# A change to a kernel

A Trainium2 kernel in raw Bass. Each change is traced through the code before it is run; then its result is given, and at the end why.

## The inputs

From the reference program:

~~~python
kernel_name = 'mk_seq_preln_d1_jaxref_r4_45ac32'
~~~

The reference program's inputs, by name, type and shape:

~~~text
L0_attn_x: float32 [2, 2048, 256]
L0_attn_W_B: float32 [16, 256]
L0_attn_W_C: float32 [16, 256]
L0_attn_W_dt1: float32 [64, 256]
L0_attn_W_dt2: float32 [256, 64]
L0_attn_b_dt2: float32 [256]
L0_attn_log_A: float32 [256, 16]
L0_attn_D_skip: float32 [256]
L0_ffn_Wr: float32 [256, 8]
L0_ffn_br: float32 [8]
L0_ffn_W1: float32 [8, 256, 1024]
L0_ffn_b1: float32 [8, 1024]
L0_ffn_W2: float32 [8, 1024, 256]
L0_ffn_b2: float32 [8, 256]
~~~

## The kernel

This version passes the check below. Parts that the changes do not touch are left out, as marked.

~~~python
from contextlib import ExitStack
from itertools import accumulate
import numpy as np
import concourse.bass as bass
from concourse import mybir
F32 = mybir.dt.float32
BF16 = mybir.dt.bfloat16
U32 = mybir.dt.uint32
ALU = mybir.AluOpType
ACT = mybir.ActivationFunctionType
AX = mybir.AxisListType
P = 128
B, T, D = 2, 2048, 256
# ... lines 14 to 17 left out
TC = 512
NC = T // TC
NQ = B * NC
# ... lines 21 to 27 left out
BATCHES = ((0, 4), (4, 7), (7, 8))
NT = NQ * TI
KEPT = [m // N % NC < NC - 1 for m in range(N * NQ)]
KEPT_POOL = [0, *accumulate(k and POOLED[KD * m] for m, k in enumerate(KEPT))]
KEPT_VECTOR = [0, *accumulate(k and not POOLED[KD * m] for m, k in enumerate(KEPT))]
POOL_PAIRS = [m for m in range(N * NQ) if POOLED[KD * m]]
HALF = P // 2
BAND = 2 * (HALF + 1)
NR, NA, NH, NHC, NCS, NW, NB = 3, 4, 8, 8, 3, 4, 6
CBD = 2 * N + R
CS = 32
MT = ROWS // P + E - 1
SURE = -(-(BATCHES[0][1] * TC - E * (P - 1)) // P)
HEAD = 12
LEVELS = BATCHES[0][1] * TI
CAP = ROWS // P
FAR = 1.0e6
EPS = 1e-5
SMALL = dict(ident=P, logA=KD * N, wr=KD * CS, umask=1, wcd=KD * CBD, wdt2=D, skip=D, band=TI * (HALF + 1), last=1,
             b1=E * KH, tri=P, e_less8=E, e_base=E, tok0=NT, j128=32, tile_no=MT, br=E)
OFF = {}
_at = 0
for _name, _w in SMALL.items():
    OFF[_name] = (_at, _at + _w)
    _at += _w
SW = _at
FIRST = ("xn0", "xn1", "bcd", "dt2_0", "brow", "dt2_1", "vlast")
FIRST_BANK = (1, 0, 1, 0, 1, 1, 0)
ODD = ("u01", "xn0", "bcd", "dt2_0", "dt2_1", "rank")
PARTS = ("bcd_a", "u_a")
UNEVACUATED = ("u01", "u23", "route", "rank", "lists", "turn") + PARTS
LATE = (("xnr0", NQ - 1), ("xnr1", NQ - 1), ("routeT", NQ - 1), ("route", NQ - 1), ("rank", NQ - 1), ("lists", 1))
def hops(q):
    if q + 1 < NQ:
        at = {1: [("cbt", q)], 2: [("xn0", q + 1)], 3: [("xn1", q + 1)], 4: [("bcd_a", q + 1)], 5: [("bcd", q + 1)],
              6: [("brow", q + 1)], 7: [("dt2_0", q + 1)], 10: [("dt2_1", q + 1), ("vlast", q + 1)], 13: [("u_a", q)],
              14: [("u01", q), ("u23", q)]}
        if q:
            at |= {8: [("xnr0", q - 1)], 9: [("xnr1", q - 1)], 11: [("routeT", q - 1)], 12: [("route", q - 1)]}
        if q == BATCHES[0][1] + 1:
            at |= {0: [("rank", BATCHES[0][1] - 1)]}
# ... lines 69 to 77 stand in the diff
for _hop in ([(name, 0) for name in FIRST] + [x for q in range(NQ) for _, some in sorted(hops(q).items()) for x in some if x[0] not in PARTS]
             + list(TAIL)):
    _name, _q = _hop
    HOP[_hop] = len(HOP)
    BANK[_hop] = 2 if _hop in LATE else int(_name in ODD) if len(BANK) >= len(FIRST) else FIRST_BANK[len(BANK)]
    BEFORE[_hop], _on[BANK[_hop]] = _on[BANK[_hop]], _hop
    if _name in ("dt2_0", "dt2_1"):
        READ[_hop] = ("dt", KD * _q + int(_name[-1]) + 1)
    elif _name == "route":
        READ[_hop] = ("lg", _q + 1)
    elif _name == "lists":
        READ[_hop] = ("ids", _q + 1)
    elif _name == "turn":
        READ[_hop] = ("xT", 2)
    elif _name == "rank":
        READ[_hop] = ("slot", [b for _, b in BATCHES].index(_q + 1) + 1)
    else:
        _by = "freev" if _name in ("u01", "u23") else "free"
        _read[_by] += 1
        READ[_hop] = (_by, _read[_by])
def wait(eng, sem, value):
    if not (isinstance(value, int) and value <= 0):
        eng.wait_ge(sem, value)
def place(g):
    q, j = divmod(g, ITEMS)
    return q, j // 4 * 2 + j % 2, j // 2 % 2
def halves_of(rows, tile):
    for r in range(2):
        a = r * TC // 2
        yield (rows[a:a + TC // 2, :].rearrange("(i c) d -> c i d", c=HALF),
               tile[HALF * r:HALF * (r + 1)])
def by_tile(ap):
    return ap.rearrange("p (r i c) -> p i r c", r=2, c=HALF)
def by_time(ap):
    return ap.rearrange("p (i r c) -> p r i c", r=2, c=HALF)
def in_tiles(ap):
    return ap.rearrange("p (r i c) -> p r i c", r=2, c=HALF)
def last_use(c):
    q, n = divmod(c, N)
# ... lines 117 to 123 left out
def wait_alone(eng, sem, value, met):
    value = value if isinstance(value, int) else eng.to_reg(value)
# ... lines 126 to 135 left out
def build(nc, x, small, w1, w2, b2, out):
    with ExitStack() as ctx:
# ... lines 138 to 146 left out
        lists = nc.dram_tensor("lists", [E * ROWS, 1], F32, kind="Internal").ap()
# ... lines 148 to 223 left out
        runs = [stx[:, 0:E * (LEVELS + 1)]] + [sb(f"run{a}", [P, E * ((b - a) * TI + 1)])[:, :]
                                               for a, b in BATCHES[1:]]
# ... lines 226 to 317 left out
        s_lists = sem("lists_loaded")
# ... lines 319 to 341 left out
        def _(eng):
# ... lines 343 to 389 left out
            def load_lists(i):
                eng.wait_ge(s_scat, 16 * TI * (BATCHES[0][1], NQ)[i])
                if i:
                    wait_read(eng, "lists", i - 1)
                eng.dma_start(lists_in.rearrange("p (a c) -> p a c", c=P),
                              lists.rearrange("(a p c) o -> p a (c o)", p=P, c=P)).then_inc(s_lists, 16)
# ... lines 396 to 434 left out
        def _(eng):
# ... lines 436 to 477 left out
            def row_products(q, b):
# ... lines 479 to 483 left out
                eng.tensor_tensor(blast[:, :], brow[b][:, TI - 1, N:2 * N], col("last").to_broadcast([P, N]), ALU.mult)\
# ... lines 485 to 505 left out
            def enlist(batch, tiles):
                wait_alone(eng, s_slot, batch + 1, s_pconst)
                for k in tiles:
                    eng.indirect_dma_start(
                        out=lists, out_offset=bass.IndirectOffsetOnAxis(ap=slotu[:, k:k + 1], axis=0),
                        in_=col("tok0", k, k + 1), in_offset=None).then_inc(s_scat, 16)
            def emit(q):
                b, first, last = q % B, q == 0, q == NQ - 1
                for n in range(N):
# ... lines 515 to 525 left out
                    if n == 9 and not last:
# ... lines 527 to 529 left out
                    if q == NQ - 3 and n > 4 and n % 2:
                        enlist(0, ((n - 5) // 2,))
                    if q == NQ - 2 and n % 2:
                        enlist(0, ((n + 11) // 2,))
                    if last and n < 2:
                        enlist(0, (n + 14,))
                    if last and 8 <= n < 11:
                        gather(n - 8, n - 8, 0)
                        b1_copy(n - 8, n - 8)
            def gather(t, u, r):
                if isinstance(t, int) and t in (0, SURE):
                    eng.wait_ge(s_ids, 1 if t == 0 else 2)
                    eng.wait_ge(s_store, 32 * (BATCHES[0][1] if t == 0 else NQ))
                listed = BATCHES[0][1] * TC if isinstance(t, int) and t < SURE else ROWS
                c = eng.value_load(tile_cu[0:1, bass.ds(t, 1)], min_val=0, max_val=E * CAP)
                wait(eng, s_yo, t - 3)
                eng.tensor_copy(gcol[u][:, :], ids[:, bass.ds(c, 1)]).then_inc(s_gcol, 1)
                wait_alone(eng, s_gcol, t + 1, s_pconst)
                eng.indirect_dma_start(
                    out=mrow[u], out_offset=None, in_=token_rows[0:listed, :],
                    in_offset=bass.IndirectOffsetOnAxis(ap=gcol[u][:, :], axis=0),
                    bounds_check=listed - 1, oob_is_err=False).then_inc(s_row[u], 16)
            def b1_copy(t, u):
                wait(eng, s_g, t - 3)
                e = eng.value_load(tile_eu[0:1, bass.ds(t, 1)], min_val=0, max_val=E - 1)
                eng.tensor_copy(b1c[u][:, :], sm[:, bass.ds(e * KH + OFF["b1"][0], KH)]).then_inc(s_b1, 1)
            def put(t, u):
                wait_alone(eng, s_yo, t + 1, s_pconst)
                eng.indirect_dma_start(
                    out=outrows, out_offset=bass.IndirectOffsetOnAxis(ap=ocol[u][:, :], axis=0),
                    in_=yo[u], in_offset=None,
                    bounds_check=ROWS - 1, oob_is_err=False).then_inc(s_out[u], 16)
            rstd(0, 1)
            eng.tensor_tensor(sg0[:, :], ve[0][:, :], rs[0][:, :], ALU.mult).then_inc(s_sg, 1)
            row_products(0, 0)
            for pair in range(2):
                make_band(pair)
            start_ahead()
            for q in range(NQ):
                emit(q)
            make_hc(ITEMS * NQ - 1)
            eng.wait_ge(s_hcp, POOL_BEFORE[-1])
            def step(t, u, r):
                if not (isinstance(t, int) and t + 3 >= MT):
                    gather(t + 3, (u + 3) % 4, r + (u + 3) // 4)
# ... lines 575 to 586 stand in the diff
                eng.wait_ge(s_out[u], 16 * ((MT - u + 3) // 4))
        @block.scalar
        def _(eng):
            eng.preload_act_table_set("natural_log_exp_and_others")
            eng.wait_ge(s_small, 16)
            eng.activation(negA[:, :], col("logA"), ACT.Exp).then_inc(s_Ae, 1)
            def evac(name, q):
                b, source = q % B, spot(name, q)
                eng.wait_ge(s_full, HOP[name, q] + 1)
                if name in ("xn0", "xn1"):
                    eng.activation(xnT[int(name[-1])], source[:, :], ACT.Copy).then_inc(s_free, 1)
                elif name == "bcd":
                    wait(eng, s_crow, 32 * q)
                    eng.activation(bcd[0:CBD, :], source[0:CBD, :], ACT.Copy).then_inc(s_free, 1)
                elif name == "brow":
                    eng.activation(brow[b], source[:, 0:TI * 2 * N].rearrange("p (i n) -> p i n", n=2 * N),
                                   ACT.Copy).then_inc(s_free, 1)
                elif name in ("dt2_0", "dt2_1"):
                    h = int(name[-1])
                    eng.activation(mag[:, h * TC:(h + 1) * TC], source[:, :], ACT.Abs).then_inc(s_pab, 1)
                elif name == "vlast":
                    eng.activation(vlast[b][:, :], source[:, 0:KD * N], ACT.Copy).then_inc(s_free, 1)
                elif name == "cbt":
                    eng.activation(cbt, source[:, 0:P], ACT.Copy).then_inc(s_free, 1)
                elif name == "routeT":
                    eng.activation(routed, source[:, 0:P], ACT.Copy).then_inc(s_free, 1)
                elif name in ("xnr0", "xnr1"):
                    eng.activation(xnrT[int(name[-1])], source[:, :], ACT.Copy).then_inc(s_free, 1)
            def soft_exp(q, h):
                part = slice(h * TC, (h + 1) * TC)
                eng.wait_ge(s_pab, KD * q + h + 1)
                eng.activation(mag[:, part], mag[:, part], ACT.Exp, scale=-1.0).then_inc(s_pms, 1)
            def soft_log(q, h):
                part = slice(h * TC, (h + 1) * TC)
                eng.wait_ge(s_pms, KD * q + h + 1)
                eng.activation(mag[:, part], mag[:, part], ACT.Ln, bias=1.0).then_inc(s_pm, 1)
            def norm1(q, tiles, rs, nm):
                for i in tiles:
                    ins = eng.activation(xin[q % B][:, i, :], xin[q % B][:, i, :], ACT.Identity,
# ... lines 626 to 652 left out
            def emit(q):
                first, last, at = q == 0, q == NQ - 1, hops(q)
                for n in range(N):
# ... lines 656 to 661 left out
                    for hop in at.get(n - 1, ()):
                        if hop[0] not in UNEVACUATED:
                            evac(*hop)
                    if not last:
# ... lines 666 to 676 left out
                    if not first and n == (13 if last else 14):
                        softmax_exp(q - 1)
            def softmax_exp(q):
                eng.wait_ge(s_lg, q + 1)
                eng.activation(lg[:, q * TI:(q + 1) * TI, :], lg[:, q * TI:(q + 1) * TI, :], ACT.Exp).then_inc(s_pe, 1)
            eng.wait_ge(s_rs[0], 1)
            norm1(0, (2, 3), rs[0], nm[0])
            for name in FIRST:
                evac(name, 0)
                if name in ("dt2_0", "dt2_1"):
                    soft_exp(0, int(name[-1]))
                if name == "dt2_0":
                    soft_log(0, 0)
                if name == "dt2_1":
                    eng.wait_ge(s_const, 3)
                    exp_a(0)
                    soft_log(0, 1)
            exp_a(1)
            for q in range(NQ):
                emit(q)
            eng.wait_ge(s_ids, 1)
            eng.wait_ge(s_w, 16 * KD * E)
            eng.wait_ge(s_wv, ITEMS * (NQ - 1))
            e0 = eng.value_load(tile_eu[0:1, 0:1], min_val=0, max_val=E - 1)
            for h in range(KD):
                ins = eng.activation(w1c[0][h], w1_sb[:, h, bass.ds(e0 * H, H)], ACT.Copy)
            ins.then_inc(s_w1c0, 1)
            eng.preload_act_table_set("gelu_and_others")
            def gelus(t, u):
                eng.wait_ge(s_b1, t + 1)
                wait(eng, s_yp, t - 1)
                for j in range(KH):
                    if j % 4 == 0:
                        eng.wait_ge(s_hps, 2 * t + j // 4 + 1)
                    g = eng.activation(hT[u % 2][:, j * P:(j + 1) * P], hps[u % 2][:, j * P:(j + 1) * P],
                                       ACT.Gelu, bias=b1c[u][:, j:j + 1])
                g.then_inc(s_g, 1)
            def step(t, u, r):
# ... lines 715 to 724 stand in the diff
        @block.tensor
        def _(eng):
            def u_product(k, q):
                at = spot("u23" if k % 2 else "u01", q)[:, k // 2 * D:(k // 2 + 1) * D]
                return eng.matmul(at, cbt[CS * k:CS * k + N + 1, :], table_of_u[CS * k:CS * k + N + 1, :],
                                  start=True, stop=True)
            def fill(name, q):
                b = q % B
                if name == "u_a":
                    wait_read(eng, *BEFORE["u01", q])
                    wait_read(eng, *BEFORE["u23", q])
                    if q == NQ - 1:
                        eng.wait_ge(s_first, 1)
                    wait_read(eng, "cbt", q)
                    for k in range(2):
                        mm = u_product(k, q)
                    mm.then_inc(s_ua, 1)
                    return
                part_of = {"bcd_a": "bcd"}.get(name, name)
                to, before = spot(part_of, q), BEFORE[part_of, q]
                if before and name not in ("bcd", "u01", "u23"):
                    wait_read(eng, *before)
                if name == "xnr0" and q == NQ - 1:
                    eng.wait_ge(s_z, 2 * NQ)
                if name in ("xn0", "xn1"):
                    h = int(name[-1])
                    if q == 0:
                        eng.wait_ge(s_xnv, 1)
                    eng.wait_ge(s_xn, q + 1)
                    for i in range(TI):
                        mm = eng.transpose(to[:, i * P:(i + 1) * P], xin[b][:, i, h * P:(h + 1) * P], ident)
                elif name in ("bcd_a", "bcd"):
                    h = int(name == "bcd")
                    wait_read(eng, f"xn{h}", q)
                    mm = eng.matmul(to[0:CBD, :], col("wcd", h * CBD, (h + 1) * CBD), xnT[h],
                                    start=(h == 0), stop=(h == KD - 1))
                    if h == 0:
                        return
# ... lines 763 to 783 left out
                elif name in ("xnr0", "xnr1"):
# ... lines 785 to 788 left out
                elif name == "route":
                    wait_read(eng, "routeT", q)
                    mm = eng.transpose(to[:, 0:P], routed, ident)
                elif name == "routeT":
                    wait_read(eng, "xnr1", q)
# ... lines 794 to 797 left out
                elif name == "rank":
                    batch = READ[name, q][1] - 1
                    tiles = (q + 1 - BATCHES[batch][0]) * TI
# ... lines 801 to 805 left out
                elif name == "lists":
                    eng.wait_ge(s_lists, 16 * (q + 1))
                    for i in range(E * CAP // P):
                        mm = eng.transpose(to[:, i * P:(i + 1) * P], lists_in[:, i * P:(i + 1) * P], ident)
                elif name == "turn":
# ... lines 811 to 856 left out
            def emit(q):
                at = hops(q)
                for n in range(N):
                    m = N * q + n
                    for hop in at.get(n, ()):
                        fill(*hop)
# ... lines 863 to 876 left out
            for name in FIRST[:-1]:
                if name == "bcd":
                    fill("bcd_a", 0)
                fill(name, 0)
# ... lines 881 to 887 left out
            fill(FIRST[-1], 0)
            for q in range(NQ):
                emit(q)
            def turn_x(t, u, r):
                eng.wait_ge(s_row[u], 16 * (r + 1))
                if isinstance(t, int) and t == 2:
# ... lines 894 to 898 left out
            def hidden(t, u):
                if isinstance(t, int) and t < 2:
                    for g in range(ITEMS * NQ - NW + 2 * t, ITEMS * NQ - NW + 2 * t + 2):
                        if pooled(g):
                            eng.wait_ge(s_h, g + 1)
                        else:
                            eng.wait_ge(s_hc, vector_before(g) + 1)
                if isinstance(t, int) and t == 0:
                    eng.wait_ge(s_w1c0, 1)
                else:
                    eng.wait_ge(s_w1c, t)
                eng.wait_ge(s_xT, t + 1)
                wait(eng, s_g, t - 1)
                for j in range(KH):
                    for h in range(KD):
                        mm = eng.matmul(hps[u % 2][:, j * P:(j + 1) * P], w1c[u % 2][h][:, j * P:(j + 1) * P],
                                        xT[u % 2][:, h * P:(h + 1) * P],
                                        start=(h == 0), stop=(h == KD - 1))
                    if j % 4 == 3:
                        mm.then_inc(s_hps, 1)
            def outputs(t, u):
                if isinstance(t, int) and t == 0:
                    eng.wait_ge(s_w2a, 16 * 4)
                    eng.wait_ge(s_w2b, 16 * RINGS)
                if isinstance(t, int) and t == 1:
                    wait_read(eng, "rank", NQ - 2)
                e = eng.value_load(tile_eu[0:1, bass.ds(t, 1)], min_val=0, max_val=E - 1)
                eng.wait_ge(s_g, t + 1)
                wait(eng, s_ys, t - 1)
                for j in range(KH):
                    mm = eng.matmul(yps[u % 2][:, 0:D], hT[u % 2][:, j * P:(j + 1) * P],
                                    w2_sb[:, bass.ds(e * KH * D + j * D, D)],
                                    start=(j == 0), stop=(j == KH - 1))
                mm.then_inc(s_yp, 1)
            hidden(0, 0)
            for g in range(ITEMS * NQ - 4, ITEMS * NQ):
                add_y(g)
            def step(t, u, r):
                if not (isinstance(t, int) and t + 1 >= MT):
# ... lines 938 to 955 stand in the diff
        def _(eng):
            own = {"ln": 0, "rt": 0, "tab": 0}
            sems = {"ln": s_ln, "rt": s_rt, "tab": s_tab}
            def done(ins, kind):
                ins.then_inc(sems[kind], 1)
                own[kind] += 1
                eng.wait_ge(sems[kind], own[kind])
            def stats(which, i, src):
                eng.bn_stats(st[which][:, i * 6:(i + 1) * 6], src).then_inc(s_ln, 1)
                own["ln"] += 1
            def aggregate(which, count):
                wait(eng, (s_xn, s_xn2)[which], count)
                wait_alone(eng, s_ln, own["ln"], s_x)
                for i in range(TI):
                    ins = eng.bn_aggr(mv[which][:, i, :], st[which][:, i * 6:(i + 1) * 6])
                ins.then_inc(s_var[which], 1)
            def ln1_stats(q, tiles):
                eng.wait_ge(s_x, 32 * (q + 1))
                for i in tiles:
                    stats(0, i, xin[q % B][:, i, :])
            eng.memset(bcd[CBD:CBD + 1, :], 1.0).then_inc(s_ones, 1)
            ln1_stats(0, range(TI))
            aggregate(0, 0)
            eng.wait_ge(s_rs[0], 1)
            for i in range(2):
                ins = eng.tensor_scalar(xin[0][:, i, :], xin[0][:, i, :], rs[0][:, i:i + 1], nm[0][:, i:i + 1], ALU.mult,
                                        ALU.add)
            ins.then_inc(s_xnv, 1)
            eng.wait_ge(s_small, 16)
            eng.wait_ge(s_Ae, 1)
            done(eng.tensor_scalar(negA[:, :], negA[:, :], -1.0, None, ALU.mult), "tab")
            done(eng.tensor_scalar(invA[:, :], negA[:, :], 1e-8, None, ALU.add), "tab")
            eng.reciprocal(invA[:, :], invA[:, :]).then_inc(s_const, 1)
            eng.wait_ge(s_const, 1)
            eng.wait_ge(s_pconst, 6)
            eng.tensor_copy(invA4[:, :, :, 0:N], invA[:, :].rearrange("p (h n) -> p h n", h=KD).unsqueeze(2)
                            .to_broadcast([P, KD, TI, N])).then_inc(s_const, 1)
            eng.tensor_copy(tri_bf[:, :], col("tri")).then_inc(s_const, 1)
# ... lines 994 to 1028 left out
            def dt_add(q, h):
                eng.wait_ge(s_pm, KD * q + h + 1)
                part = slice(h * TC, (h + 1) * TC)
                eng.scalar_tensor_tensor(dts[q % B][:, part], spot(f"dt2_{h}", q)[:, :], 0.0, mag[:, part], ALU.max,
# ... lines 1033 to 1063 left out
            def logits(q):
                rows, mine = spot("route", q), lg[:, q * TI:(q + 1) * TI, :]
                top = rows[:, 256:256 + TI]
                eng.wait_ge(s_full, HOP["route", q] + 1)
                done(eng.tensor_tensor(mine, rows[:, 0:P].rearrange("p (i e) -> p i e", e=CS)[:, :, 0:E],
                                       col("br").unsqueeze(1).to_broadcast([P, TI, E]), ALU.add), "rt")
                done(eng.tensor_reduce(top, mine, AX.X, ALU.max), "rt")
                eng.tensor_tensor(mine, mine, top.unsqueeze(2).to_broadcast([P, TI, E]), ALU.subtract)\
                   .then_inc(s_lg, 1)
            def choose(batch, part):
                q0, q1 = BATCHES[batch]
                tiles = (q1 - q0) * TI
                mine = lg[:, q0 * TI:q1 * TI, :]
                free = scratch if batch + 1 < len(BATCHES) else YY[:, 800:1024]
                top = free[:, 0:tiles]
                found = free[:, 64:64 + tiles * E].rearrange("p (i e) -> p i e", e=E)
                less8 = col("e_less8").unsqueeze(1).to_broadcast([P, tiles, E])
                def over_e(ap):
                    return ap.unsqueeze(2).to_broadcast([P, tiles, E])
                if part == 0:
                    wait_read(eng, *(("u01", q1), ("u01", q1), ("route", NQ - 1))[batch])
                    eng.wait_ge(s_pe, q1)
                    done(eng.tensor_reduce(top, mine, AX.X, ALU.add), "rt")
                    done(eng.reciprocal(top, top), "rt")
                elif part == 1:
                    done(eng.tensor_tensor(mine, mine, over_e(top), ALU.mult), "rt")
                    done(eng.tensor_reduce(top, mine, AX.X, ALU.max), "rt")
                elif part == 2:
                    done(eng.tensor_tensor(found, mine, over_e(top), ALU.is_equal), "rt")
                    done(eng.tensor_tensor(found, found, less8, ALU.mult), "rt")
                else:
                    done(eng.tensor_reduce(top, found, AX.X, ALU.min), "rt")
                    eng.tensor_tensor(onehot[:, 0:tiles, :], over_e(top), less8, ALU.is_equal).then_inc(s_oh, 1)
            def place_tokens(batch, parts=(0, 1)):
                q0, q1 = BATCHES[batch]
                tiles = (q1 - q0) * TI
                ranks = spot("rank", q1 - 1)
                totals = ranks[:, 128:128 + (tiles + 1) * E].rearrange("p (e i) -> p e i", i=tiles + 1)
                slot = ranks[:, 0:tiles * E].rearrange("p (i e) -> p i e", e=E)
                slotf = ranks[:, 288:288 + tiles]
                before = col("e_base").unsqueeze(2) if batch == 0 else run[batch - 1][:, :, (q0 - BATCHES[batch - 1][0]) * TI:(q0 - BATCHES[batch - 1][0]) * TI + 1]
                if 0 in parts:
                    eng.wait_ge(s_full, HOP["rank", q1 - 1] + 1)
                    keep = z[1][:, 256:256 + E * (tiles + 1)]
                    done(eng.memset(keep, 1.0), "rt")
                    done(eng.memset(keep.rearrange("p (e k) -> p e k", e=E)[:, :, 0:1], 0.0), "rt")
                    done(eng.tensor_copy(totals[:, :, 0:1], before), "rt")
                    done(eng.tensor_tensor_scan(runs[batch], keep,
                                                ranks[:, 128:128 + (tiles + 1) * E], 0.0, ALU.mult, ALU.add), "rt")
                if 1 not in parts:
                    return
                done(eng.tensor_tensor(slot, slot, run[batch][:, :, 0:tiles].rearrange("p e i -> p i e"), ALU.add), "rt")
                done(eng.tensor_tensor(slot, slot, onehot[:, 0:tiles, :], ALU.mult), "rt")
                done(eng.tensor_reduce(slotf, slot, AX.X, ALU.add), "rt")
                eng.tensor_copy(slotu[:, q0 * TI:q1 * TI], slotf).then_inc(s_slot, 1)
            def first_table(step):
                part = misc[1]
                cnt, full, room = part[:, 0:E], part[:, 8:8 + E], early[:, :]
                te, tc = part[:, 24:24 + SURE], part[:, 40:40 + SURE]
                over = part[:, 64:64 + E * LEVELS].rearrange("p (e j) -> p e j", j=LEVELS)
                past = part[:, 256:256 + SURE * E].rearrange("p (k e) -> p k e", e=E)
# ... lines 1125 to 1141 left out
                    done(eng.tensor_copy(tc, kth), "tab")
                    done(eng.tensor_tensor(past, over_k(cum[:, 1:E + 1]), tc.unsqueeze(2).to_broadcast([P, SURE, E]),
                                           ALU.is_le), "tab")
                    done(eng.tensor_reduce(te, past, AX.X, ALU.add), "tab")
                elif step == 3:
                    done(eng.tensor_tensor(past, past, over_k(room), ALU.mult), "tab")
                    done(eng.tensor_reduce(tc, past, AX.X, ALU.add), "tab")
                    done(eng.memset(red[:, 0:1], FAR), "tab")
                else:
                    done(eng.tensor_copy(tile_eu[:, 0:SURE], te), "tab")
                    done(eng.tensor_copy(ids[:, E * CAP:E * CAP + 1], red[:, 0:1]), "tab")
                    eng.tensor_tensor(tile_cu[:, 0:SURE], tc, kth, ALU.add).then_inc(s_first, 1)
            def keep_ids(i):
                eng.wait_ge(s_full, HOP["lists", i] + 1)
                if i:
                    eng.wait_ge(s_gcol, SURE)
                eng.tensor_copy(ids[:, 0:E * CAP], spot("lists", i)[:, 0:E * CAP]).then_inc(s_ids, 1)
            def emit(q):
                first, last = q == 0, q == NQ - 1
                def between(j, gap):
                    if not first:
                        if (j, gap) in ((3, 1), (4, 1)):
                            finish_rows(q - 1, j - 3)
                        if (j, gap) in ((5, 1), (6, 1)):
                            ln2_stats(j - 5, q - 1)
                        if (j, gap) == (7, 1):
                            aggregate(1, q - 1)
                        if (j, gap) == ((24, 0) if last else (26, 0)):
                            logits(q - 1)
                    if not last and (j, gap) in ((19, 1), (25, 1)):
                        dt_add(q + 1, int(j == 25))
                    if (j, gap) in (((9, 1), (11, 1)) if last else ((29, 1), (31, 0))):
                        u_times_x(q, int(j in (11, 31)))
                    if q == BATCHES[0][1] and j > 29:
                        choose(0, 2 * j + gap - 60)
                    if q == BATCHES[0][1] + 1 and j == 2:
                        place_tokens(0, (gap,))
                    if q == NQ - 2 and (j > 29 or (j, gap) == (29, 1)):
# ... lines 1180 to 1187 stand in the diff
                for j in range(ITEMS):
                    g = ITEMS * q + j
                    scan(g)
                    between(j, 0)
                    if g % KD and not pooled(g):
                        make_hc(g - 1)
                        if KEPT[g // KD]:
                            keep_h(g)
                        make_hc(g)
                    between(j, 1)
            for q in range(1, NQ):
                eng.wait_ge(s_ahead[q - 1], 32)
                for i in range(TI):
                    k = (q - 1) * TI + i
                    eng.bn_stats(stx[:, k * 6:(k + 1) * 6], x_ahead(q)[:, i, :]).then_inc(s_ln, 1)
                    own["ln"] += 1
            assert own["ln"] == NQ * TI
            eng.wait_ge(s_ln, NQ * TI)
            for k in range(AH):
                ins = eng.bn_aggr(mvx[:, k, :], stx[:, k * 6:(k + 1) * 6])
            ins.then_inc(s_varx, 1)
            eng.wait_ge(s_pconst, 8)
            eng.wait_ge(s_init, 16)
            eng.wait_ge(s_const, 3)
            eng.wait_ge(s_skip, 1)
            eng.scalar_tensor_tensor(table_of_u, YY[:, 0:D], col("umask"), table_of_u, ALU.mult, ALU.add)\
               .then_inc(s_skip, 1)
            for h in range(KD):
                dt_add(0, h)
            for q in range(NQ):
                emit(q)
            def copy_W1(t, u):
                wait(eng, s_hps, 2 * t - 2)
                e = eng.value_load(tile_eu[0:1, bass.ds(t, 1)], min_val=0, max_val=E - 1)
                for h in range(KD):
                    c = eng.tensor_copy(w1c[u % 2][h], w1_sb[:, h, bass.ds(e * H, H)])
                c.then_inc(s_w1c, 1)
            def copy_xT(t, u):
                eng.wait_ge(s_xTp, t - 1)
                wait(eng, s_hps, 2 * t - 2)
                eng.tensor_copy(xT[u % 2], xTps).then_inc(s_xT, 1)
            eng.wait_ge(s_w, 16 * KD * E)
# ... lines 1230 to 1242 stand in the diff
                kth = col("tile_no", 0, left)
                te, tc = tile_e[:, 0:left], tile_c[:, 0:left]
                def over_k(ap):
                    return ap.unsqueeze(1).to_broadcast([P, left, E])
                done(eng.tensor_scalar(cum[:, :], cum[:, :], float(SURE), None, ALU.min), "tab")
                done(eng.tensor_tensor(mine, cum[:, 1:E + 1], cum[:, 0:E], ALU.subtract), "tab")
                done(eng.tensor_tensor(cnt, run[-1][:, :, TI], col("e_base"), ALU.subtract), "tab")
                g1 = big[:, 0:E * 32].rearrange("p (e j) -> p e j", j=32)
                done(eng.tensor_tensor(g1, cnt.unsqueeze(2).to_broadcast([P, E, 32]),
                                       col("j128").unsqueeze(1).to_broadcast([P, E, 32]), ALU.is_gt), "tab")
                done(eng.tensor_reduce(ntile, g1, AX.X, ALU.add), "tab")
                done(eng.tensor_tensor(ntile, ntile, mine, ALU.subtract), "tab")
                done(eng.memset(z[1][:, 257:257 + E], 1.0), "tab")
                done(eng.tensor_tensor_scan(cum[:, 1:E + 1], z[1][:, 257:257 + E], ntile, 0.0, ALU.mult, ALU.add),
                     "tab")
                done(eng.tensor_tensor(ntile, ntile, mine, ALU.add), "tab")
                done(eng.tensor_tensor(ntile[:, 0:E - 1], mine[:, 1:E], ntile[:, 0:E - 1], ALU.subtract), "tab")
                done(eng.tensor_scalar(ntile[:, E - 1:E], ntile[:, E - 1:E], -1.0, None, ALU.mult), "tab")
                done(eng.tensor_scalar(ntile, ntile, float(CAP), None, ALU.add), "tab")
                g2 = big[:, 0:left * E].rearrange("p (k e) -> p k e", e=E)
                g3 = big2[:, 0:left * E].rearrange("p (k e) -> p k e", e=E)
                done(eng.tensor_tensor(g2, over_k(cum[:, 1:E + 1]), kth.unsqueeze(2).to_broadcast([P, left, E]),
                                       ALU.is_le), "tab")
                done(eng.tensor_reduce(te, g2, AX.X, ALU.add), "tab")
                done(eng.tensor_tensor(g3, g2, over_k(ntile), ALU.mult), "tab")
                done(eng.tensor_reduce(tc, g3, AX.X, ALU.add), "tab")
                done(eng.scalar_tensor_tensor(tc, tc, early[:, 0:1], kth, ALU.add, ALU.add), "tab")
                done(eng.tensor_scalar(tile_cu[:, SURE:], tc, float(E * CAP), None, ALU.min), "tab")
                done(eng.tensor_scalar(tile_eu[:, SURE:], te, float(E - 1), None, ALU.min), "tab")
            def finish(t, u, r):
                e = eng.value_load(tile_eu[0:1, bass.ds(t, 1)], min_val=0, max_val=E - 1)
                wait(eng, s_out[u], 16 * r)
                eng.tensor_copy(ocol[u][:, :], gcol[u][:, :])
                eng.wait_ge(s_yp, t + 1)
                eng.tensor_tensor(yo[u], yps[u % 2][:, 0:D], b2_sb[:, bass.ds(e * D, D)], ALU.add)\
                   .then_inc(s_ys, 1)
                eng.wait_ge(s_ys, t + 1)
                eng.tensor_tensor(yo[u], yo[u], mrow[u][:, D:2 * D], ALU.add).then_inc(s_yo, 1)
# ... lines 1281 to 1299 stand in the diff
    import concourse.bacc as bacc
    from concourse.bass_utils import run_bass_kernel_spmd
    a = {k.removeprefix("L0_"): np.asarray(v) for k, v in inputs.items()}
    def halves(w):
        return w.reshape(KD, P, -1).transpose(1, 0, 2).reshape(P, -1)
    f = np.float32
    one = np.arange(P)
    wdt2 = np.zeros((P, D), f)
    wdt2[2 * N:CBD] = a["attn_W_dt2"].T
    wdt2[CBD] = a["attn_b_dt2"]
    skip = np.zeros((P, D), f)
    skip[N::CS] = a["attn_D_skip"]
    wr = np.zeros((D, CS), f)
    wr[:, 0:E] = a["ffn_Wr"]
    band = np.zeros((P, TI, HALF + 1), f)
    band[one, :, one % HALF] = 1.0
    band[one, :, one % HALF + 1] = -1.0
    band[P - 1, TI - 1, HALF] = 0.0
    band = band.reshape(P, -1)
    parts = dict(
        ident=np.eye(P, dtype=f), logA=halves(a["attn_log_A"]),
        wr=halves(wr), umask=-(one % CS < N).astype(f)[:, None],
        wcd=halves(np.concatenate([a["attn_W_C"], a["attn_W_B"], a["attn_W_dt1"]]).T), wdt2=wdt2, skip=skip, band=band,
        last=(one == P - 1).astype(f)[:, None],
        b1=a["ffn_b1"].reshape(E, KH, P).transpose(2, 0, 1).reshape(P, -1),
        tri=(one[:, None] < one[None, :]).astype(f),
        e_less8=np.tile(np.arange(E, dtype=f) - E, (P, 1)),
        e_base=np.tile(np.arange(E, dtype=f) * ROWS, (P, 1)),
        tok0=(np.arange(NQ)[None, :, None] * TC + np.arange(TI)[None, None, :] * HALF
              + (one // HALF * TI * HALF + one % HALF)[:, None, None]).reshape(P, -1).astype(f),
        j128=np.tile(np.arange(32, dtype=f) * P, (P, 1)),
        tile_no=np.tile(np.arange(MT, dtype=f), (P, 1)),
        br=np.tile(a["ffn_br"], (P, 1)))
    assert list(parts) == list(SMALL)
    arrays = {
        "x_in": np.ascontiguousarray(a["attn_x"]),
        "small_in": np.ascontiguousarray(np.concatenate(list(parts.values()), axis=1)),
        "w1_in": np.ascontiguousarray(
            a["ffn_W1"].reshape(E, KD, P, H).transpose(2, 1, 0, 3).reshape(P, KD, E * H)),
# ... lines 1339 to 1349 left out
~~~

## The check

Each version is built for the chip and then run in the instruction-level simulator with its race detector on. The run must end, and the outputs must be finite and agree with the reference within bounds. A version can fail by a data race, a semaphore race, a deadlock, NaN or inf, wrong values, a read of memory that it has not written, or a refusal by the build. The simulator fills memory that was never written with NaN and refuses most reads of bytes that still belong to an earlier tile. The race detector takes semaphore waits and drains, with what follows from them, as order. Queue order serves between TensorE's matmuls and transposes, except in the row-tile case below; on another engine it does not order a compute instruction's write after an earlier compute instruction's read, whatever the distance. It also counts as data races, when nothing orders them, two engines on one PSUM bank and 32-partition quadrant, reads included; two matmuls from different row tiles of one tiling mode into one bank and quadrant; and two Pool instructions in which different Q7 cores both read or both write the same 16 partitions, the cores being counted from each operand's start partition. A wait on an engine's compute instruction covers its earlier compute instructions. Most reads of SBUF or PSUM bytes last written under another tensor's name are refused, padding included.

## Change 1, to the kernel above

~~~diff
--- before.py
+++ after.py
@@ -69,9 +69,9 @@
     else:
         at = {1: [("cbt", q)], 3: [("u_a", q)], 4: [("u01", q), ("u23", q)], 6: [("lists", 0)],
               8: [("xnr0", q - 1)], 9: [("xnr1", q - 1)], 10: [("routeT", q - 1)], 11: [("route", q - 1)],
-              13: [("turn", 0)], 15: [("rank", 6)]}
+              13: [("turn", 0)]}
     return at
-TAIL = LATE
+TAIL = (("rank", BATCHES[1][1] - 1),) + LATE
 HOP, BANK, BEFORE, READ = {}, {}, {}, {}
 _read = {"free": 0, "freev": 0}
 _on = [None, None, None]
@@ -575,12 +575,10 @@
                     b1_copy(t + 3, (u + 3) % 4)
                 if isinstance(t, int) and t == 0:
                     rstd(1, NQ)
-                if isinstance(t, int) and t < 3:
-                    if t == 0:
-                        eng.wait_ge(s_lists, 16)
-                    enlist(1, range(16 + 4 * t, 20 + 4 * t))
+                    eng.wait_ge(s_lists, 16)
+                    enlist(1, range(16, 28))
                 put(t, u)
-                if isinstance(t, int) and t == 3:
+                if isinstance(t, int) and t == 1:
                     enlist(2, range(28, NT))
             expert_tiles(eng, step)
             for u in range(4):
@@ -715,10 +713,8 @@
                 gelus(t, u)
                 if isinstance(t, int) and t == 1:
                     norm2(NQ - 1, range(TI))
-                    for name in ("xnr0", "xnr1"):
+                    for name in ("xnr0", "xnr1", "routeT"):
                         evac(name, NQ - 1)
-                if isinstance(t, int) and t == 2:
-                    evac("routeT", NQ - 1)
                     softmax_exp(NQ - 1)
                     eng.preload_act_table_set("gelu_and_others")
             expert_tiles(eng, step)
@@ -938,18 +934,13 @@
                     hidden(t + 1, (u + 1) % 4)
                 if not (isinstance(t, int) and t + 2 >= MT):
                     turn_x(t + 2, (u + 2) % 4, r + (u + 2) // 4)
+                if isinstance(t, int) and t == 0:
+                    for hop in TAIL[0:5]:
+                        fill(*hop)
+                outputs(t, u)
                 if isinstance(t, int) and t == 1:
-                    fill("xnr1", NQ - 1)
-                outputs(t, u)
-                if isinstance(t, int) and t == 0:
-                    fill("xnr0", NQ - 1)
-                if isinstance(t, int) and t == 1:
-                    fill("routeT", NQ - 1)
-                if isinstance(t, int) and t == 2:
-                    fill("route", NQ - 1)
+                    fill("rank", NQ - 1)
                 if isinstance(t, int) and t == 3:
-                    fill("rank", NQ - 1)
-                if isinstance(t, int) and t == 5:
                     fill("lists", 1)
             expert_tiles(eng, step)
         @block.vector
@@ -1180,8 +1171,6 @@
                         first_table(2 * j + gap - 59)
                     if last and (j, gap) == (15, 0):
                         keep_ids(0)
-                    if last and (j, gap) in ((27, 0), (27, 1), (28, 0), (29, 0)):
-                        choose(1, 2 * j + gap - 54 - int(j == 29))
                     if last and (j, gap) == (28, 1):
                         eng.wait_ge(s_full, HOP["turn", 0] + 1)
                         eng.tensor_copy(z[0][:, :], spot("turn", 0)).then_inc(s_xT, 2)
@@ -1230,13 +1219,15 @@
             eng.wait_ge(s_wv, ITEMS * NQ)
             eng.wait_ge(s_hcp, POOL_BEFORE[-1])
             copy_W1(1, 1)
-            place_tokens(1)
+            for part in range(4):
+                choose(1, part)
             q = NQ - 1
             for i in range(2):
                 finish_rows(q, i)
             for i in range(2):
                 ln2_stats(i, q)
             aggregate(1, q)
+            place_tokens(1)
             def last_table():
                 left = MT - SURE
                 cnt, ntile, mine = ntok[:, :], col("tri", 16, 16 + E), early[:, :]
@@ -1281,19 +1272,19 @@
             def step(t, u, r):
                 if not (isinstance(t, int) and t + 2 >= MT):
                     copy_W1(t + 2, (u + 2) % 4)
-                    if isinstance(t, int) and t == 3:
-                        for part in range(4):
-                            choose(2, part)
                     copy_xT(t + 2, (u + 2) % 4)
+                if isinstance(t, int) and t == 0:
+                    logits(NQ - 1)
+                    for part in range(4):
+                        choose(2, part)
                 if isinstance(t, int) and t == 0:
                     eng.wait_ge(s_b2, 16 * 2)
                 finish(t, u, r)
+                if isinstance(t, int) and t == 1:
+                    place_tokens(2)
                 if isinstance(t, int) and t == 2:
-                    logits(NQ - 1)
+                    last_table()
                 if isinstance(t, int) and t == 3:
-                    place_tokens(2)
-                    last_table()
-                if isinstance(t, int) and t == 5:
                     keep_ids(1)
             expert_tiles(eng, step)
 def kernel(**inputs):
~~~

### Trace

1. The diff, in order.
- `hops`: the last step drops `("rank", 6)` at n=15. `TAIL` becomes that rank followed by `LATE`. This alters `HOP`, `BEFORE` and `s_full` order, with rank 6 still in bank 1 (`ODD`).
- Pool step: `enlist(1, range(16, 28))` runs whole at t=0 behind `s_lists`, and `enlist(2, ...)` moves from t=3 to t=1.
- Scalar step: `routeT` and `softmax_exp` move from t=2 to t=1.
- Tensor step: five fills at t=0 before `outputs(0)`, `rank` 7 at t=1 after `outputs(1)`, `lists` 1 at t=3 (was 5).
- Vector `emit`: `choose(1, ...)` is removed.
- Vector before the steps: `choose(1)` is added, and `place_tokens(1)` goes after `aggregate(1, q)`.
- Vector step: `logits` and `choose(2)` at t=0, `place_tokens(2)` at t=1, `last_table` at t=2, `keep_ids(1)` at t=3 (was 5).

2. Fill order against `HOP`. `TAIL` lists rank 6, xnr0, xnr1, routeT, route, rank 7, lists 1. The tensor engine fills `TAIL[0:5]` at t=0, then rank 7, then lists 1. The counts of `s_full` match the fills.

3. Does rank 6 have its inputs and its bank? Its predecessor on bank 1 is `("u01", 7)`, and `fill` waits for that read. `choose(1)` now precedes `finish_rows`, and its part 0 keeps `wait_read` on u01 of 7 and `wait_ge(s_pe, 7)`. The fill's own wait on `s_oh` is in left-out lines. `place_tokens(1)` waits `s_full` for rank 6 and ends with `s_slot` 2. The next printed user after the rank, `outputs(1)`, still has `wait_read(eng, "rank", NQ - 2)`.

4. Does `place_tokens(1)`, now after `finish_rows(7)`, spoil z? It memsets `z[1][:, 256:256+E*(tiles+1)]`. In the last step, `z[0]` receives the transposed x under `s_xT` 2, and `hidden(0)` and `hidden(1)` wait on that count as their operands. So `finish_rows(7, 0)` could not have written `z[0]` afterwards. By the same form, half 1 would not leave row data in `z[1]`. The body of `finish_rows` is left out, so this is an inference only.

5. Can the five fills at t=0 hang? The tensor engine runs `hidden(1)`, `turn_x(2)`, then rank 6.
- xnr0 needs `s_z` 16 and, presumably, the result of `norm2(7)`. The scalar engine runs that at t=1 after `gelus(1, 1)`.
- `gelus(1)` waits `s_hps` 3 and then 4, both posted by `hidden(1)`, already issued. Its `wait(eng, s_yp, 0)` is dropped.
- Pool's `rstd(1, NQ)` follows `gather(3)`, whose `s_yo` wait has value 0. It needs the vector's `aggregate(1, 7)`, which comes before `place_tokens(1)`.
- The scalar engine then evacuates xnr0, xnr1 and routeT, so the tensor engine can fill route.
- Vector step 0: `copy_W1(2)` needs `s_hps` 2 and `copy_xT(2)` needs `s_xTp` 1, both earlier. `logits(7)` reads route, `softmax_exp(7)` waits `s_lg` 8, and `choose(2)` waits `s_pe` 8. `outputs(0)` then gives `finish(0)` its `s_yp` 1.
No cycle appears among these lines; the one-line wait inside `turn_x(2)` is left out.

6. The scatters. Pool at t=0 holds `enlist(1)` behind `s_slot` 2 and `s_lists` 16, so the first list load has landed before the table changes. At t=1 it does `put(1)` (`s_yo` 2), then `enlist(2)` behind `s_slot` 3. The vector posts that in `place_tokens(2)` after `finish(1)`. Rank 7 is filled after `outputs(1)`, and `choose(2)` has already run on the vector queue. The total is 16 + 12 + 4 = 32 scatters, so `s_scat` reaches 512, what `load_lists(1)` needs. Thus the second list load can complete, and the lists fill at t=3 can follow.

7. `keep_ids(1)` at vector t=3. It waits `s_full` for lists 1, then:
`eng.wait_ge(s_gcol, SURE)`.
What is SURE? `SURE = -(-(BATCHES[0][1] * TC - E * (P - 1)) // P)` = ceil((2048 - 127E)/128). E itself is in left-out lines. `first_table` lays `cnt` at `part[:, 0:E]` and `full` at `part[:, 8:8 + E]`, both live in one buffer, which with `e_less8` points to E = 8. Then 1032/128 rounds up to 9. A smaller E only raises SURE.

8. Who can bring `s_gcol` to 9? Each `gather(t)` increments it once: tiles 0, 1, 2 in Pool's `emit(7)`, then `gather(t + 3)` in step t. The ninth is `gather(8)`, in Pool step 5. It begins with `wait(eng, s_yo, t - 3)`, that is `s_yo` >= 5, before its `tensor_copy(gcol...)`.

9. Who posts `s_yo`? Only the vector's `finish(t)`, once per tile: `eng.tensor_tensor(yo[u], ...).then_inc(s_yo, 1)`. By hand:
- `finish(0)` to `finish(3)`: `s_yo` = 4.
- Pool step 3: `gather(6)` needs `s_yo` 3, giving `s_gcol` 7; `put(3)` needs 4.
- Pool step 4: `gather(7)` needs `s_yo` 4, giving `s_gcol` 8; `put(4)` needs `s_yo` 5 and stops.
- Vector step 3, after `finish(3)`: `keep_ids(1)` waits `s_gcol` 9.
- The fifth `s_yo` belongs to `finish(4)` in vector step 4, behind that wait.
Pool therefore stops in `put(4)`, short even of `gather(8)`. The vector waits for Pool and Pool for the vector.

10. Was the old place free of it? At t=5, `keep_ids(1)` followed `finish(5)` with `s_yo` = 6. `put(4)` and `gather(8)` could pass, and `s_gcol` 9 arrived. Moving the call two tiles earlier crosses the limit. Step t can rely on at most `gather(t + 4)`, which is `s_gcol` t + 5: 8 at t=3.

11. Could the vector's wait be skipped? `i` is 1, so `if i:` takes it, and no other printed line increments `s_gcol`. The old guards used integer t up to 5, so t=3 is an unrolled step and the call is made.

12. `last_table` at t=2 follows `place_tokens(2)` on the same queue and needs no later Pool work. It adds no earlier stop.

13. Weighing: the moves at t=0 to t=2 close on their waits as far as printed lines show. The wait of `keep_ids(1)` at t=3 cannot be met on any schedule, since its ninth gather needs a `finish` behind it. The forecast is a hang, with Pool in `put(4)` and the vector in `keep_ids(1)`; a race in left-out code is the lesser possibility.

Verdict before the run: it deadlocks (chance of passing: 3 in 100).

### Result

The version deadlocked.

~~~text
DeadlockException: Deadlock detected!
simulate(): machine quiescent with 14 timeline(s) still parked — deadlock:
  Core 0: DVE waits for PL, PL waits for DVE.
  The program has branches, so an instruction said to be still to come may never run.
  Core 0: DVE is stuck at I-12217 (TensorCopy, kernel.py:1149): gather_index_copied (Sem170) is 8 and must be >= 9. PL I-2533 (TensorCopy, kernel.py:546) would add 1, but comes 6 instructions after I-2521, where PL is stuck; 10
~~~

## Trying a fix

Steps 8 to 10 found it. DVE is parked in `keep_ids(1)`, with Sem170 at 8 against `SURE` = 9; PL is parked before the copy of `gather(8)`. The call must follow `finish(4)`, so vector step 4 is its earliest place. The message is cut after "10".

~~~diff
--- before.py
+++ after.py
@@ -1285,5 +1285,5 @@
                 if isinstance(t, int) and t == 2:
                     last_table()
-                if isinstance(t, int) and t == 3:
+                if isinstance(t, int) and t == 4:
                     keep_ids(1)
             expert_tiles(eng, step)
~~~

`finish(4)` raises `s_yo` to 5, which releases `put(4)` and then `gather(8)`; that brings `s_gcol` to 9 without a later `finish`. `gather(9)` in Pool step 6 still finds `s_ids` 2 reachable. The stuck copy also waited on `s_full`, so the second list was evidently filled. The risk is a race or wrong value that the hang hid, in scratch space or banks whose lines are left out, since routing now runs earlier. A pass is likelier than not. Chance of passing: 77 in 100.

The patched version passed the check.

The run confirms the order that the fix supplies: behind `finish(4)`, the wait in `keep_ids(1)` can be met, and no second fault that the hang had hidden shows in the check; the patched version was not run on a chip. The patch cures the fault. It gives up one of the two steps by which the change advanced this copy. The tensor engine's fill of the second list stays at t=3, as the change put it.

## Why change 1 failed

The rule comes from the code: two engines deadlock when each waits for an increment that lies behind the other's wait, with no other increment to stand in for it, whatever the schedule. Before the change `keep_ids(1)` stood at t=5, behind `finish(5)`, so the `finish` that Pool needed had always been issued first. A chip would hang too (not run); the Trainium skill's page on debugging hangs names unsatisfiable semaphore waits as a usual cause.

The trace in hindsight. The forecast was right, by the real cause. Steps 8 and 9 decided it, and step 10's bound, t + 5, gives the first step that suffices, t=4, where the patched version puts the call.

Step 1 is false in one point: the `HOP`, `BEFORE` and `s_full` order do not change. `("rank", 6)` was already the last hop of the last step, and it now heads `TAIL`, directly after `("turn", 0)` and before `LATE`. Only the place of its fill in the tensor queue moves, and the verdict does not rest on this point.

Step 7 inferred E = 8 because its line is left out; the message's threshold confirms SURE. Step 4 rested on the unprinted body of `finish_rows`, and step 5 left open a one-line wait in `turn_x(2)`. Pool got through `gather(7)`, so the moves at t=0 to t=2 did not hang, and the patched version, which keeps them, passed. The lesser possibility in step 13, a race in left-out code, did not appear.

To carry over. When a wait is moved earlier in an engine's queue, compute the highest value its semaphore can reach from work that needs, of that engine, only the instructions before the wait, and compare it with the wait. Here step t allows `s_gcol` t + 5, so a wait for 9 fits no step before t=4.
